# A change to a kernel

A Trainium2 kernel in raw Bass. Each change is traced through the code before it is run; then its result is given, and at the end why.

## The inputs

From the reference program:

~~~python
kernel_name = 'mk_audio_tower_d1_tok_aud1d768_r4_e335ca'
~~~

The reference program's inputs, by name, type and shape:

~~~text
x: float32 [64, 20000]
L0_tok_conv_w0: float32 [128, 1, 10]
L0_tok_ln_g0: float32 [128]
L0_tok_ln_b0: float32 [128]
L0_tok_conv_w1: float32 [128, 128, 3]
L0_tok_ln_g1: float32 [128]
L0_tok_ln_b1: float32 [128]
L0_tok_conv_w2: float32 [128, 128, 3]
L0_tok_ln_g2: float32 [128]
L0_tok_ln_b2: float32 [128]
L0_tok_conv_w3: float32 [128, 128, 3]
L0_tok_ln_g3: float32 [128]
L0_tok_ln_b3: float32 [128]
L0_tok_conv_w4: float32 [128, 128, 3]
L0_tok_ln_g4: float32 [128]
L0_tok_ln_b4: float32 [128]
L0_tok_conv_w5: float32 [128, 128, 2]
L0_tok_ln_g5: float32 [128]
L0_tok_ln_b5: float32 [128]
L0_tok_conv_w6: float32 [128, 128, 2]
L0_tok_ln_g6: float32 [128]
L0_tok_ln_b6: float32 [128]
L0_tok_fln_g: float32 [128]
L0_tok_fln_b: float32 [128]
L0_tok_proj_w: float32 [128, 192]
L0_tok_proj_b: float32 [192]
L0_attn_w_qkv: float32 [192, 576]
L0_attn_b_qkv: float32 [576]
L0_attn_w_proj: float32 [192, 192]
L0_attn_b_proj: float32 [192]
L0_ffn_Wsc: float32 [192, 4]
L0_ffn_bsc: float32 [4]
L0_ffn_W1c: float32 [4, 192, 768]
L0_ffn_b1c: float32 [4, 768]
L0_ffn_W2c: float32 [4, 768, 192]
L0_ffn_b2c: float32 [4, 192]
L0_ffn_Wsu: float32 [192, 4]
L0_ffn_bsu: float32 [4]
L0_ffn_W1u: float32 [4, 192, 768]
L0_ffn_b1u: float32 [4, 768]
L0_ffn_W2u: float32 [4, 768, 192]
L0_ffn_b2u: float32 [4, 192]
~~~

## The kernel

This version passes the check below. Parts that the changes do not touch are left out, as marked.

~~~python
from contextlib import ExitStack
import numpy as np
import concourse.bass as bass
from concourse import mybir
ALU = mybir.AluOpType
ACT = mybir.ActivationFunctionType
F32 = mybir.dt.float32
I32 = mybir.dt.int32
U32 = mybir.dt.uint32
BF16 = mybir.dt.bfloat16
AX_X = mybir.AxisListType.X
P = 128
B, SAMPLES = 64, 20000
STRIDE0, TAPS0 = 5, 10
RES0 = 16
Q = SAMPLES // (STRIDE0 * RES0)
SPAN = STRIDE0 * RES0
HALF = RES0 // 2
XR = HALF * TAPS0
PAIRS = B // 2
N = 2 * Q
BLK = Q // 2
QUAD = 32
# ... lines 24 to 26 left out
CB = C2 - P
HEAD = 16
EPS = 1e-5
NE, FF = 4, 768
FC = FF // P
CAP = B * T6 // NE
TAPS = {1: 3, 2: 3, 3: 3, 4: 3, 5: 2, 6: 2, 7: 1}
TAP0 = {1: 0, 2: 3, 3: 6, 4: 9, 5: 12, 6: 14, 7: 16}
NTAP = 17
TOKENS = B * T6
COMMON = (TOKENS + NE * (P - 1)) // P
UNIQUE = (TOKENS - CAP + NE * (P - 1)) // P
UNIQUE += (COMMON + UNIQUE) % 2
TILES = COMMON + UNIQUE
ROWS = TILES * P
TRASH = [ROWS, ROWS + PAIRS * P]
SLOTS = [(3, 0), (3, 1), (1, 0), (1, 1), (1, 2), (4, 0), (1, 3), (1, 4), (1, 5), (5, 0), (1, 6), (1, 7), (2, 0),
         (6, 0), (2, 1), (2, 2), (2, 3), (7, 0)]
TAIL = [(3, 0), (3, 1), (4, 0), (5, 0), (6, 0), (7, 0)]
NS = len(SLOTS)
SPREAD = {4: N, 5: 2 * T5, 6: 2 * T6, 7: 2 * T6}
LAG = 3
EXTRA = {0: "z", 1: "a0", 2: "pc", 3: "a1", 4: "pb", 5: "a2", 6: "l a3", 7: "l", 8: "a4", 9: "l a5 l", 10: "l",
         11: "a6", 12: "l", 13: "l a7 l", 14: "l", 15: "a8 l", 16: "l", 17: "R S l l R T l l l R"}
ATT = 9
def residue(k):
    return (k + 2) % RES0
def order(slots, with_next, with_att):
    n, l0 = len(slots), 0
    if n < NS:
        return [(what, s) for s in range(n) for what in ("tap0", "tap1", "conv", "colsum", "split", "bcast")]
    out, bc = [], 0
    for s in range(n):
        out.append(("tap0", s))
        if s >= LAG:
            out.append(("bcast", bc))
            bc += 1
        out.append(("tap1", s))
        if s:
            out.append(("colsum", s - 1))
        out.append(("conv", s))
        for word in EXTRA.get(s, "").split():
            if word == "S":
                out.append(("colsum", s))
            elif word == "T":
                out.append(("split", s))
            elif word == "R":
                out.append(("bcast", bc))
                bc += 1
            elif word[0] == "a":
                if with_att:
                    out.append(("att", int(word[1:])))
            elif with_next:
                if word == "l":
                    out.append(("l0", l0))
                    l0 += 1
                else:
                    out.append(({"z": "zmm", "pc": "psum", "pb": "pbc"}[word], s))
    assert bc == n and l0 in (0, RES0)
    return out
def audio_tower(nc, xt, w0, wc, aff, projw, projb, wqkv, bq, bkv, wproj, bproj, wr, br, w1, b1, w2, b2,
                ident, center, ones, onesc, gmask, rmask, amask, valid, bmask, tri, iota, ids, select, partm,
                xs_dram, yc_dram, yu_dram, out):
    with ExitStack() as ctx:
        def sb(name, shape, dt=F32):
            return ctx.enter_context(nc.sbuf_tensor(name, shape, dt))
        def psum(name, shape):
            return ctx.enter_context(nc.psum_tensor(name, shape, F32))
        def sem(name):
            return ctx.enter_context(nc.semaphore(name))
# ... lines 97 to 122 left out
        QP = Q + 1
# ... lines 124 to 143 left out
        def view(name):
            a = pool[0:views[name][0], starts[name]:starts[name] + size_of[name]]
            if len(views[name]) == 3:
                a = a.rearrange("p (a n) -> p a n", a=views[name][1])
            return a
# ... lines 149 to 170 left out
        def spare():
            c = next(credits)
            return credit[:, c:c + 1]
        tv = sb("tv", [P, 1])
        trs = sb("trs", [P, 1])
        NT = PAIRS + 2
# ... lines 177 to 198 left out
        gelu_done = sem("gelu_done")
# ... lines 200 to 202 left out
        newton = sem("newton")
# ... lines 204 to 240 left out
        def take(n):
            nonlocal o
            o += n
            return pool[:, o - n:o]
# ... lines 245 to 265 left out
        HID_BANKS = [(0, 4), (4, FC)]
        BITS = 27
        STEPS = 8
        NEWTON = 9
        N_WLOADS = 31
        yu = w1_all[:, 0:PAIRS * C2].rearrange("p (j n) -> p j n", j=PAIRS)
        @block.sync
        def _(sp):
# ... lines 274 to 287 left out
            def load_pair(i):
                cols = xt[:, bass.ds(i * N, N)]
                for r in range(RES0):
                    lo = STRIDE0 * r
                    k = min(TAPS0, SPAN - lo)
                    p0 = (r % HALF) * TAPS0
                    sp.dma_start(xin[p0:p0 + k, r // HALF, :], cols[lo:lo + k, :]).then_inc(load_x, 16)
                over = xt[0:TAPS0 - STRIDE0, bass.ds(i * N, N)].rearrange("p (b q) -> p b q", b=2)
                sp.dma_start(xin[XR - (TAPS0 - STRIDE0):XR, 1, :].rearrange("p (b q) -> p b q", b=2)[:, :, 0:Q - 1],
                             over[:, :, 1:Q]).then_inc(load_x, 16)
# ... lines 298 to 313 left out
            def load_tile(row, k):
                sp.dma_start(xt_tok[k], xs_dram[bass.ds(row, P), :]).then_inc(x_load[k], 16)
            def store_tile(t, k, rows):
                rows, row = (yc_dram, t * P) if rows == "common" else (yu_dram, (t - COMMON) * P)
                sp.dma_start(rows[bass.ds(row, P), :], y_tok[k]).then_inc(y_store[k], 16)
            def steps(g, rows):
                for k in range(2):
                    sp.wait_ge(xt_ps, 2 * g + (k + 1))
                    load_tile((2 * g + 2 + k) * P, k)
                    if rows[k]:
                        sp.wait_ge(y_sb, 2 * g + (k + 2))
                        store_tile(2 * g + (k - 1), 1 - k, rows[k])
            sp.wait_ge(scattered[0], 16 * PAIRS)
            for k in range(2):
                load_tile(k * P, k)
            half = COMMON // 2
            steps(0, (None, "common"))
            with sp.Fori(0, half - 2) as g:
                steps(g + 1, ("common", "common"))
            sp.wait_ge(scattered[1], 16 * PAIRS)
            steps(half - 1, ("common", "common"))
            steps(half, ("common", "unique"))
            with sp.Fori(0, UNIQUE // 2 - 2) as g:
                steps(g + (half + 1), ("unique", "unique"))
            for t in range(TILES - 3, TILES):
# ... lines 339 to 346 left out
        XLOADS = RES0 + 1
        @block.gpsimd
        def _(pool_e):
# ... lines 350 to 356 left out
            nc.gpsimd.memset(zrow[:], 0.0)
            nc.gpsimd.memset(xn, 0.0)
            nc.gpsimd.memset(xin, 0.0).then_inc(inited, 1)
            def token_rstd(i, k):
                pool_e.wait_ge(tvar_ready, i * 2 + k // 6 + 1)
                nc.gpsimd.tensor_tensor(trs[:], tv[:], mhalf[:, 0:1], ALU.pow).then_inc(trstd_ready, 1)
            def body(i, slots, with_next, with_att):
                for what, k in order(slots, with_next, with_att):
                    if what == "att" and k in (0, 6):
                        token_rstd(i, k)
            with pool_e.Fori(0, PAIRS - 1) as i:
                body(i, SLOTS, True, True)
            body(PAIRS - 1, SLOTS, False, True)
            for k in (0, 6):
                token_rstd(PAIRS, k)
            body(PAIRS, TAIL, False, False)
            for k in (0, 6):
                token_rstd(PAIRS + 1, k)
            pool_e.wait_ge(cleared, 16 * TILES // 2)
            offset = bass.IndirectOffsetOnAxis
            for u in range(2):
                pool_e.wait_ge(placed, u + 1)
                for j in range(PAIRS):
                    nc.gpsimd.indirect_dma_start(xs_dram, offset(ap=dest[:, u, j:j + 1], axis=0), x2[:, 2 + j, :],
                                                 None).then_inc(scattered[u], 16)
            pool_e.wait_ge(scattered[1], 16 * PAIRS)
            for k in range(2):
                pool_e.wait_ge(y_store[k], 16 * (COMMON // 2 + 1))
            for j in range(PAIRS):
                nc.gpsimd.indirect_dma_start(x2[:, 2 + j, :], None, yc_dram,
                                             offset(ap=src[:, 0, j:j + 1], axis=0)).then_inc(gathered_c, 16)
            for k in range(2):
                pool_e.wait_ge(y_store[k], 16 * (TILES // 2 + 1))
            for j in range(PAIRS):
                nc.gpsimd.indirect_dma_start(yu[:, j, :], None, yu_dram,
                                             offset(ap=src[:, 1, j:j + 1], axis=0)).then_inc(gathered_u[j // 8], 16)
        @block.scalar
        def _(act):
            def l0_tile(i, k):
                r = residue(k)
                act.wait_ge(l0_ready, i * RES0 + k + 1)
                act_in = ps_l0[:, k % 2, 0:N].rearrange("p (b q) -> p b q", b=2)
                nc.scalar.activation(act0[:, r, :, 0:Q], act_in, ACT.Gelu, bias=aff_sb[:, 1, 0:1],
                                     scale=aff_sb[:, 0, 0:1]).then_inc(l0_gelu, 1)
            def finish(i, slots, s):
                layer, t = slots[s]
                n = SPREAD.get(layer, N)
                act.wait_ge(norm_done, i * NS + s + 4)
                src = nrm[:, s % 2, 0:n].rearrange("p (b q) -> p b q", b=2)
                dst = {1: act1[:, t, :, 0:Q], 2: act2[:, t % 4, :, 0:Q], 3: act3[:, t % 2, :, 0:Q],
                       4: act4, 5: act5, 6: act6.rearrange("p (b q) -> p b q", b=2), 7: nout[:, :, 0:T6]}[layer]
                nc.scalar.activation(dst, src, ACT.Identity if layer == 7 else ACT.Gelu,
                                     bias=aff_sb[:, 1, layer:layer + 1],
                                     scale=aff_sb[:, 0, layer:layer + 1]).then_inc(gelu_done, 1)
            def body(i, slots, with_next):
                for what, k in order(slots, with_next, False):
                    if what == "conv":
                        act.wait_ge(y_ready, i * NS + k + 1)
                        n = SPREAD.get(slots[k][0], N)
                        nc.scalar.activation(sq[:, k % 2, 0:n], ps_y[:, k % 2, 0:n], ACT.Square).then_inc(sq_done, 1)
                        act.wait_ge(norm_done, i * NS + k + 1)
                        nc.scalar.activation(ycp[:, k % LAG, 0:n], ps_y[:, k % 2, 0:n], ACT.Identity).then_inc(ycopy_done, 1)
                    elif what == "bcast":
                        finish(i, slots, k)
                    elif what == "l0":
                        l0_tile(i + 1, k)
            act.wait_ge(load_w, 16 * N_WLOADS)
            for _ in range(2):
                nc.scalar.activation(spare(), ones_sb[:, 0:1], ACT.Gelu).then_inc(gelu_done, 1)
            for r in range(RES0):
                l0_tile(0, r)
            with act.Fori(0, PAIRS - 1) as i:
                body(i, SLOTS, True)
            body(PAIRS - 1, SLOTS, False)
            body(PAIRS, TAIL, False)
            act.wait_ge(shifted, 1)
            nc.scalar.activation(rt[:, 1:3, :], rt[:, 1:3, :], ACT.Exp).then_inc(exp_done, 1)
            def hidden(t, k):
                for c, (f0, f1) in enumerate(HID_BANKS):
                    act.wait_ge(hid_ps, 2 * t + (c + 1))
                    nc.scalar.activation(hid[k][:, f0:f1, :],
                                         up_banks[k][:, c, 0:(f1 - f0) * P].rearrange("p (f n) -> p f n", f=f1 - f0),
                                         ACT.Gelu).then_inc(hid_sb, 1)
            with act.Fori(0, TILES // 2) as g:
                for k in range(2):
                    hidden(2 * g + k, k)
        @block.vector
        def _(dve):
            links = [0]
            def link(ins, base=0):
                links[0] += 1
                ins.then_inc(dve_seq, 1)
                dve.wait_ge(dve_seq, base + links[0])
            dve.wait_ge(inited, 1)
            dve.wait_ge(load_w, 16 * N_WLOADS)
            nc.vector.memset(spare(), 0.0).then_inc(att_sb, 1)
            for _ in range(LAG):
                nc.vector.memset(spare(), 0.0).then_inc(norm_done, 1)
            for _ in range(2):
# ... lines 456 to 472 left out
            ATT_LINKS = 7
            def rsqrt(i):
                n = [0]
                def then(ins):
                    n[0] += 1
                    ins.then_inc(newton, 1)
                    dve.wait_ge(newton, i * NEWTON + n[0])
                v, y, a, c, d = pv[0:BLK, :], nt[0:BLK, 0, :], nt[0:BLK, 1, :], nt[0:BLK, 2, :], nt[0:BLK, 3, :]
                then(nc.vector.tensor_scalar(v, ps_v[0:BLK, 256:320], EPS, EPS, ALU.add, ALU.max))
# ... lines 482 to 493 left out
            def prep(i, what):
                if what == "zmm":
                    dve.wait_ge(z_ready, i + 1)
                    nc.vector.tensor_tensor(prod, ps_l0[0:XR, :, 0:N], xin, ALU.mult).then_inc(prod_done, 1)
                elif what == "psum":
                    dve.wait_ge(psum_ready, i + 1)
                    rsqrt(i)
                elif what == "pbc":
                    dve.wait_ge(pbc_ready, i + 1)
                    nc.vector.tensor_tensor(xnorm[:], ps_l0[0:XR, :, 0:N], xin, ALU.mult).then_inc(xn_ready, 1)
            def layernorm(i, half, src, base):
                link(nc.vector.bn_stats(st[:], src), base)
                nc.vector.memset(zero1[:], 0.0)
                link(nc.vector.bn_aggr(mv[:], st[:]), base)
                nc.vector.tensor_scalar(tv[:], mv[:, 1:2], EPS, None, ALU.add).then_inc(tvar_ready, 1)
                dve.wait_ge(trstd_ready, i * 2 + half + 1)
                return nc.vector.tensor_scalar(xn[:, 0:C2], src, mv[:, 0:1], trs[:], ALU.subtract, ALU.mult)
            def attention(i, k):
                if k == 0:
                    links[0] = LINK0
                base = i * ATT_LINKS
                dve.wait_ge(att_ps, i * ATT + k + 1)
                if k == 0:
                    link(nc.vector.tensor_tensor(hb[:], ps_a[:, 0:C2], projb_sb[:], ALU.add), base)
                    layernorm(i, 0, hb[:], base)
                    last = nc.vector.tensor_tensor(hp[:], hb[:], bproj_sb[:], ALU.add)
                elif k == 1:
                    last = nc.vector.tensor_copy(xnT[:], ps_a[:, 0:2 * P].rearrange("p (a n) -> p a n", a=2))
                elif k == 2:
                    nc.vector.tensor_scalar(qT[:, 0, :], ps_a[:, 0:P], bq_sb[:, 0:1], None, ALU.add)
                    last = nc.vector.tensor_scalar(qT[0:CB, 1, :], ps_a[0:CB, P:2 * P], bq_sb[0:CB, 1:2], None, ALU.add)
                elif k == 3:
                    link(nc.vector.tensor_tensor(kv[:], ps_a[:, 0:2 * C2], bkv_sb[:], ALU.add), base)
                    for b in range(2):
                        last = nc.vector.tensor_scalar(km[:, b, :], kv[:, 0:C2], bmask_sb[:, b:b + 1], None, ALU.mult)
                elif k == 4:
                    m = ps_a[:, 0:2 * C2].rearrange("p (b n) -> p b n", b=2)
                    nc.vector.tensor_tensor(ms[:, :, 0:P], m[:, :, 0:P],
                                            amask_sb[:, 0:P].unsqueeze(1).to_broadcast([P, 2, P]), ALU.mult)
                    last = nc.vector.tensor_tensor(ms[0:CB, :, P:C2], m[0:CB, :, P:C2],
                                                   amask_sb[0:CB, P:C2].unsqueeze(1).to_broadcast([CB, 2, CB]), ALU.mult)
                elif k == 5:
                    nc.vector.tensor_copy(oT[:, 0, :], ps_a[:, 0:P])
                    last = nc.vector.tensor_copy(oT[0:CB, 1, :], ps_a[0:CB, P:2 * P])
                elif k == 6:
                    nc.vector.tensor_tensor(h2_flat[:, bass.ds(i * C2, C2)], ps_a[:, 0:C2], hp[:], ALU.add)
                    link(nc.vector.tensor_tensor(hb[:], ps_a[:, 0:C2], hp[:], ALU.add), base)
                    last = layernorm(i, 1, hb[:], base)
                elif k == 7:
                    both = ps_a[:, 0:2 * P].rearrange("p (a n) -> p a n", a=2)
                    nc.vector.tensor_copy(x2T[:], both)
                    last = nc.vector.tensor_copy(x2_flat[:, bass.ds(i * C2, C2)], xn[:, 0:C2])
                else:
                    last = nc.vector.tensor_tensor(lg_flat[:, bass.ds(i * 2 * NE, 2 * NE)],
                                                   ps_a[:, 0:2 * NE], br_sb[:], ALU.add)
                last.then_inc(att_sb, 1)
            def body(i, slots, with_next, with_att):
                unsplit = None
                for what, k in order(slots, with_next, with_att):
                    T = i * NS + k
                    n = SPREAD.get(slots[k][0], N) if what in ("split", "colsum", "bcast") else 0
                    if what == "colsum":
                        newton_and_split((T, n // 4, k % 2), unsplit)
                        unsplit = (T, n // 4, k % 2)
                    elif what == "split":
                        newton_and_split(None, unsplit)
                        unsplit = None
                    elif what == "bcast":
                        dve.wait_ge(bcast_ready, T + 1)
                        dve.wait_ge(gelu_done, T + 1)
                        dve.wait_ge(ycopy_done, T + 3)
                        nc.vector.tensor_tensor(nrm[:, k % 2, 0:n], ycp[:, k % LAG, 0:n], ps_r[:, k % 2, 0:n],
                                                ALU.mult).then_inc(norm_done, 1)
                    elif what == "att":
                        attention(i, k)
                    elif what in ("zmm", "psum", "pbc"):
                        prep(i + 1, what)
            stt, ts, tt = nc.vector.scalar_tensor_tensor, nc.vector.tensor_scalar, nc.vector.tensor_tensor
            def newton_step(slot, n):
# ... lines 573 to 589 left out
                elif n == 6:
                    last = stt(a, d, -0.5 * 0.375 ** 3, d, ALU.mult, ALU.mult)
                else:
                    last = tt(c, a, v, ALU.mult)
                last.then_inc(steps_v, 1)
            def split_step(slot, n):
# ... lines 596 to 605 left out
                elif n == 3:
                    stt(rest[:, 0:w], high[:, 0:w], partm_sb[:, 0:1], rstd[:, 0:w], ALU.mult, ALU.add).then_inc(split_seq, 1)
                else:
                    dve.wait_ge(split_seq, T * 2 + 2)
                    stt(parts[:, b, 0:w], second[:, 0:w], partm_sb[:, 1:2], rest[:, 0:w], ALU.mult, ALU.add).then_inc(rstd_ready, 1)
            def newton_and_split(slot, before):
                for n in range(STEPS):
                    if slot is not None:
                        newton_step(slot, n)
                    if before is not None and n < 5:
                        split_step(before, n)
            dve.wait_ge(load_x, 16 * XLOADS)
            for what in ("zmm", "psum", "pbc"):
                prep(0, what)
            with dve.Fori(0, PAIRS - 1) as i:
                body(i, SLOTS, True, True)
            body(PAIRS - 1, SLOTS, False, True)
            for k in range(ATT):
                attention(PAIRS, k)
            body(PAIRS, TAIL, False, False)
            for k in range(ATT):
                attention(PAIRS + 1, k)
            assert links[0] == LINK0 + ATT_LINKS, links[0] - LINK0
            dve.wait_ge(att_sb, ATT * (PAIRS + 2) + 1)
            nc.vector.memset(spare(), 0.0).then_inc(logits_done, 1)
            steps = [0]
            def then(ins):
                steps[0] += 1
                ins.then_inc(route_seq, 1)
                dve.wait_ge(route_seq, steps[0])
            def row(r, n=1):
                return rt[:, r, 0:n * PAIRS]
            def mat(r):
                return rt[:, r, :].rearrange("p (e j) -> p e j", e=NE)
            def rep(a):
                return a.unsqueeze(1).to_broadcast([P, NE, PAIRS])
            logit = [lg[:, 2:2 + PAIRS, NE * u:NE * (u + 1)] for u in range(2)]
            for u in range(2):
                then(nc.vector.tensor_reduce(row(3 + u), logit[u], AX_X, ALU.max))
                then(nc.vector.tensor_tensor(mat(1 + u), logit[u].rearrange("p j e -> p e j"), rep(row(3 + u)), ALU.subtract))
                then(nc.vector.tensor_scalar(rt[:, 5 + u, :], rt[:, 1 + u, :], 0.0, None, ALU.is_equal))
            nc.vector.memset(spare(), 0.0).then_inc(shifted, 1)
            dve.wait_ge(exp_done, 1)
            for u in range(2):
# ... lines 650 to 654 left out
                for e in range(1, NE):
                    then(nc.vector.tensor_copy(row(12), mat(5 + u)[:, e, :]))
                    then(nc.vector.tensor_tensor(mat(5 + u)[:, e, :], row(12), row(11), ALU.is_gt))
                    then(nc.vector.tensor_tensor(row(11), row(11), row(12), ALU.max))
                then(nc.vector.tensor_copy(wm[:, u, :], row(9 + u)))
            for u in range(2):
                then(nc.vector.tensor_scalar(rt[:, 5 + u, :], rt[:, 5 + u, :], valid_sb[:], None, ALU.mult))
            def before():
                then(nc.vector.tensor_copy(mat(17), ps_a[:, 128:256].rearrange("p (e j) -> p e j", e=NE)))
                then(nc.vector.memset(rt[:, 18, :], 0.0))
                then(nc.vector.tensor_copy(mat(18)[:, :, 1:PAIRS], mat(17)[:, :, 0:PAIRS - 1]))
                a, b_ = 18, 19
                d = 1
                while d < PAIRS:
                    then(nc.vector.tensor_copy(rt[:, b_, :], rt[:, a, :]))
                    then(nc.vector.tensor_tensor(mat(b_)[:, :, d:PAIRS], mat(a)[:, :, d:PAIRS], mat(a)[:, :, 0:PAIRS - d], ALU.add))
                    a, b_ = b_, a
                    d *= 2
                return a
            def places(u, counted):
                base, tiles = (0, COMMON) if u == 0 else (COMMON, UNIQUE)
                nc.vector.memset(spare(), 0.0).then_inc(count_ready, 1)
                dve.wait_ge(count_sum, counted)
                a = before()
                then(nc.vector.tensor_tensor(cnt[:, 6, :], mat(a)[:, :, PAIRS - 1], mat(17)[:, :, PAIRS - 1], ALU.add))
                then(nc.vector.tensor_scalar(cnt[:, 6, :], cnt[:, 6, :], 1.0 / P, None, ALU.mult))
                then(nc.vector.tensor_tensor(ntile, cnt[:, 6, :].unsqueeze(2).to_broadcast([P, NE, PAIRS]),
                                             rep(iota_sb[:, 0:PAIRS]), ALU.is_gt))
                then(nc.vector.tensor_reduce(cnt[:, 7, :], ntile, AX_X, ALU.add))
                then(nc.vector.memset(begin[:, 0:1], 0.0))
                for e in range(1, NE):
                    then(nc.vector.tensor_tensor(begin[:, e:e + 1], begin[:, e - 1:e], cnt[:, 7, e - 1:e], ALU.add))
                for e in range(1, NE):
                    nc.vector.tensor_scalar(later[:, e, 0:tiles], iota_sb[:, 0:tiles], begin[:, e:e + 1], None, ALU.is_ge)
                then(nc.vector.memset(later[:, 0, 0:tiles], float(NE * u)))
                for e in range(1, NE):
                    then(nc.vector.tensor_tensor(later[:, 0, 0:tiles], later[:, 0, 0:tiles], later[:, e, 0:tiles], ALU.add))
                then(nc.vector.tensor_copy(expert[:, base:base + tiles], later[:, 0, 0:tiles]))
                then(nc.vector.tensor_tensor(rt[:, a, :], rt[:, a, :], ps_a[:, 256:384], ALU.add))
                then(nc.vector.tensor_scalar(begin[:], begin[:], float(P), None, ALU.mult))
                then(nc.vector.tensor_tensor(mat(a), mat(a), begin[:].unsqueeze(2).to_broadcast([P, NE, PAIRS]), ALU.add))
                then(nc.vector.tensor_tensor(rt[:, a, :], rt[:, a, :], rt[:, 16, :], ALU.mult))
                then(nc.vector.tensor_reduce(row(20), mat(a).rearrange("p e j -> p j e"), AX_X, ALU.add))
                then(nc.vector.tensor_reduce(row(22), mat(16).rearrange("p e j -> p j e"), AX_X, ALU.add))
                then(nc.vector.tensor_copy(src[:, u, :], row(20)))
                then(nc.vector.tensor_scalar(row(22), row(22), -1.0, 1.0, ALU.mult, ALU.add))
                then(nc.vector.scalar_tensor_tensor(row(23), ids_sb[:], float(TRASH[u] - base * P), row(22), ALU.add, ALU.mult))
                then(nc.vector.scalar_tensor_tensor(row(23), row(23), float(base * P), row(20), ALU.add, ALU.add))
                then(nc.vector.tensor_copy(dest[:, u, :], row(23)))
                nc.vector.memset(spare(), 0.0).then_inc(placed, 1)
# ... lines 705 to 710 left out
            PER = 5
# ... lines 712 to 714 left out
                def link_b(ins):
                    n[0] += 1
                    ins.then_inc(route_seq, 1)
                    dve.wait_ge(route_seq, b * PER + (seq0 + n[0]))
# ... lines 719 to 751 left out
            def first_weights(t, k, free=True):
                e = dve.value_load(expert[0:1, bass.ds(t, 1)], min_val=0, max_val=2 * NE - 1)
                if free:
                    dve.wait_ge(hid_ps, 2 * t - 2)
                nc.vector.tensor_copy(w1_cur[k][:, 0, :], w1_all[:, bass.ds(e * (2 * FF), FF)])
                nc.vector.tensor_copy(w1_cur[k][0:CB + 1, 1, :],
                                      w1_all[0:CB + 1, bass.ds(e * (2 * FF) + FF, FF)]).then_inc(w1_ready, 1)
            def channel_major(t, k):
                dve.wait_ge(xt_ps, t + 1)
                nc.vector.tensor_copy(xt_ch[k][:, 0, :], ps_v[:, 0:P])
                nc.vector.tensor_copy(xt_ch[k][0:CB, 1, :], ps_v[0:CB, P:2 * P]).then_inc(xt_sb, 1)
            def expert_rows(t, k, turn):
                e = dve.value_load(expert[0:1, bass.ds(t, 1)], min_val=0, max_val=2 * NE - 1)
                dve.wait_ge(down_ps, t + 1)
                dve.wait_ge(y_store[k], 16 * turn + 16)
                nc.vector.tensor_tensor(y_tok[k], out_banks[k][:, 0:C2], b2_flat[:, bass.ds(e * C2, C2)],
                                        ALU.add).then_inc(y_sb, 1)
# ... lines 769 to 803 left out
        def _(pe):
# ... lines 805 to 815 left out
            def prep(i, what):
                if what == "zmm":
                    pe.wait_ge(load_x, (i + 1) * (16 * XLOADS))
                    pe.wait_ge(l0_gelu, i * RES0)
                    for h in range(2):
                        last = mm(ps_l0[0:XR, h, 0:N], gram[:], xin[:, h, :], start=True, stop=True)
                    last.then_inc(z_ready, 1)
                elif what == "psum":
                    pe.wait_ge(prod_done, i + 1)
                    for j in range(4):
                        for h in range(2):
                            c0 = 256 + (j * 2 + h) * HALF
                            last = mm(ps_v[0:BLK, c0:c0 + HALF], prod[:, h, j * BLK:(j + 1) * BLK], rmask_sb[:],
                                      start=True, stop=True)
                    last.then_inc(psum_ready, 1)
                elif what == "pbc":
                    pe.wait_ge(prstd_ready, i + 1)
                    for h in range(2):
                        for j in range(4):
                            last = mm(ps_l0[0:XR, h, j * BLK:(j + 1) * BLK], prx[0:BLK, (2 * j + h) * XR:(2 * j + h + 1) * XR], id_sb[0:BLK, 0:BLK], start=True, stop=True)
                    last.then_inc(pbc_ready, 1)
            def l0_tile(i, k):
                r = residue(k)
                if k < 2:
                    pe.wait_ge(xn_ready, i + 1)
                else:
                    pe.wait_ge(l0_gelu, i * RES0 + k - 1)
                mm(ps_l0[:, k % 2, 0:N], w0r[:, r % HALF, :], xnorm[:, r // HALF, :], start=True, stop=True).then_inc(l0_ready, 1)
            def need(i, slots, s):
                layer, t = slots[s]
                at = {x: k for k, x in enumerate(slots)}
                if layer == 1:
                    last = max((2 * t + k - 2) % RES0 for k in range(3))
                    pe.wait_ge(l0_gelu, i * RES0 + last + 1)
                elif layer == 2:
                    pe.wait_ge(gelu_done, i * NS + max(at[(1, (2 * t + k) % 8)] for k in range(3)) + 3)
                elif layer == 3:
                    pe.wait_ge(gelu_done, i * NS + 2)
                elif layer == 4:
                    pe.wait_ge(gelu_done, i * NS + max(at[(3, t)] for t in range(2)) + 3)
                else:
                    pe.wait_ge(gelu_done, i * NS + at[(layer - 1, 0)] + 3)
            def taps(layer, t):
                if layer in (1, 2, 3):
                    src = {1: act0, 2: act1, 3: act2}[layer]
                    R = {1: 16, 2: 8, 3: 4}[layer]
                    return [src[:, (2 * t + k) % R, :, (2 * t + k) // R:(2 * t + k) // R + Q] for k in range(3)]
                if layer == 4:
                    return [act3[:, k % 2, :, k // 2:k // 2 + Q] for k in range(3)]
                if layer == 5:
                    return [act4[:, :, k:k + 2 * T5 - 1:2] for k in range(2)]
                if layer == 6:
                    return [act5[:, :, k:k + 2 * T6 - 1:2] for k in range(2)]
                return [act6.rearrange("p (b q) -> p b q", b=2)]
            def conv(i, slots, s, part):
                layer, t = slots[s]
                n = SPREAD.get(layer, N)
                rows = taps(layer, t)
                first = max(0, len(rows) - 2) if part == 1 else len(rows) - 1 if part == 2 else 0
                last_tap = {0: len(rows) - 2, 1: len(rows) - 1, 2: len(rows)}[part]
                if first == 0:
                    need(i, slots, s)
                    pe.wait_ge(ycopy_done, i * NS + s + 1)
                for k in range(first, last_tap):
                    last = mm(ps_y[:, s % 2, 0:n].rearrange("p (b q) -> p b q", b=2), wcv[:, TAP0[layer] + k, :], rows[k],
                              start=(k == 0), stop=(k == len(rows) - 1))
                if part == 2:
                    last.then_inc(y_ready, 1)
            def colsum(i, slots, s):
                pe.wait_ge(sq_done, i * NS + s + 1)
                if s or slots is TAIL:
                    pe.wait_ge(steps_v, (i * NS + s) * STEPS - (STEPS - 2))
                w = SPREAD.get(slots[s][0], N) // 4
                for j in range(4):
                    last = mm(ps_v[QUAD * j:QUAD * (j + 1), 0:w], ones_sb[:], sq[:, s % 2, j * w:(j + 1) * w],
                              start=True, stop=True)
                last.then_inc(colsum_ready, 1)
            def bcast(i, slots, s):
                pe.wait_ge(rstd_ready, i * NS + s + 1)
                pe.wait_ge(norm_done, i * NS + s + 2)
                w = SPREAD.get(slots[s][0], N) // 4
                for j in range(4):
                    last = mm(ps_r[:, s % 2, j * w:(j + 1) * w], select_sb[:, j, :], parts[:, s % 2, 0:w],
                              start=True, stop=True)
                last.then_inc(bcast_ready, 1)
            def attention(i, k, before=None):
                pe.wait_ge(att_sb, i * ATT + k + 1)
                if k == 0:
                    pe.wait_ge(gelu_done, (i * NS if before is None else before) + 2)
                    last = mm(ps_a[:, 0:C2], nout[:].rearrange("p b q -> p (b q)"), projw_sb[:], start=True, stop=True)
                elif k in (1, 7):
                    for c in range(2):
                        last = nc.tensor.transpose(ps_a[:, c * P:(c + 1) * P], xn[:, c * P:(c + 1) * P], id_sb[:])
                elif k == 2:
                    for c, w in ((0, P), (1, CB)):
                        mm(ps_a[0:w, c * P:(c + 1) * P], wqkv_sb[:, 0, c * P:c * P + w], xnT[:, 0, :], start=True, stop=False)
                        last = mm(ps_a[0:w, c * P:(c + 1) * P], wqkv_sb[0:CB, 1, c * P:c * P + w], xnT[0:CB, 1, :],
                                  start=False, stop=True)
                elif k == 3:
                    mm(ps_a[:, 0:2 * C2], xnT[:, 0, :], wqkv_sb[:, 0, C2:3 * C2], start=True, stop=False)
                    last = mm(ps_a[:, 0:2 * C2], xnT[0:CB, 1, :], wqkv_sb[0:CB, 1, C2:3 * C2], start=False, stop=True)
                elif k == 4:
                    for b in range(2):
                        mm(ps_a[:, b * C2:b * C2 + P], km[:, b, 0:P], kv[:, C2:C2 + P], start=True, stop=True)
                        last = mm(ps_a[0:CB, b * C2 + P:(b + 1) * C2], km[:, b, P:C2], kv[:, C2 + P:2 * C2],
                                  start=True, stop=True)
                elif k == 5:
                    for b in range(2):
                        cols = slice(PAD6 * b, PAD6 * (b + 1))
                        mm(ps_a[:, cols], ms[:, b, 0:P], qT[:, 0, cols], start=True, stop=True)
                        last = mm(ps_a[0:CB, P + PAD6 * b:P + PAD6 * (b + 1)], ms[0:CB, b, P:C2], qT[0:CB, 1, cols],
                                  start=True, stop=True)
                elif k == 6:
                    mm(ps_a[:, 0:C2], oT[:, 0, :], wproj_sb[:, 0, :], start=True, stop=False)
                    last = mm(ps_a[:, 0:C2], oT[0:CB, 1, :], wproj_sb[0:CB, 1, :], start=False, stop=True)
                else:
                    mm(ps_a[:, 0:2 * NE], x2T[:, 0, :], wr_sb[:, 0, :], start=True, stop=False)
                    last = mm(ps_a[:, 0:2 * NE], x2T[0:CB, 1, :], wr_sb[0:CB, 1, :], start=False, stop=True)
                last.then_inc(att_ps, 1)
            def body(i, slots, with_next, with_att):
                for what, k in order(slots, with_next, with_att):
                    if what in ("tap0", "tap1", "conv"):
                        conv(i, slots, k, ("tap0", "tap1", "conv").index(what))
                    elif what == "colsum":
                        colsum(i, slots, k)
                    elif what == "bcast":
                        bcast(i, slots, k)
                    elif what == "att":
                        attention(i, k)
                    elif what == "l0":
                        l0_tile(i + 1, k)
                    elif what == "psum":
                        pe.wait_ge(steps_v, (i * NS + k) * STEPS - (STEPS - 2))
                        prep(i + 1, what)
                        pe.wait_ge(newton, (i + 1) * NEWTON + 1)
                    else:
                        prep(i + 1, what)
            for what in ("zmm", "psum", "pbc"):
                prep(0, what)
            for r in range(RES0):
                l0_tile(0, r)
            with pe.Fori(0, PAIRS - 1) as i:
                body(i, SLOTS, True, True)
            body(PAIRS - 1, SLOTS, False, True)
            for k in range(ATT):
                attention(PAIRS, k)
            body(PAIRS, TAIL, False, False)
            for k in range(ATT):
                attention(PAIRS + 1, k, before=PAIRS * NS + len(TAIL))
            def places(n):
                pe.wait_ge(count_ready, n)
                mm(ps_a[:, 128:256], ones_pp[:], rt[:, 16, :], start=True, stop=True)
                mm(ps_a[:, 256:384], tri_sb[:], rt[:, 16, :], start=True, stop=True).then_inc(count_sum, 1)
            places(1)
            with pe.Fori(0, BITS) as b:
                pe.wait_ge(count_ready, b + 2)
                mm(ps_a[:, 0:NE], ones_pp[:], cnt[:, 4, :], start=True, stop=True).then_inc(count_sum, 1)
# ... lines 973 to 978 left out
            def transpose(t, k, turn):
                pe.wait_ge(x_load[k], 16 * turn + 16)
                pe.wait_ge(xt_sb, t + 1)
                nc.tensor.transpose(ps_v[:, 0:P], xt_tok[k][:, 0:P], id_sb[:])
                nc.tensor.transpose(ps_v[0:CB, P:2 * P], xt_tok[k][:, P:C2], id_sb[:]).then_inc(xt_ps, 1)
            def up(t, k):
                pe.wait_ge(xt_sb, t + 2)
                pe.wait_ge(w1_ready, t + 1)
                for c, (f0, f1) in enumerate(HID_BANKS):
                    for f in range(f0, f1):
                        at_f = up_banks[k][:, c, (f - f0) * P:(f - f0 + 1) * P]
                        mm(at_f, w1_cur[k][:, 0, f * P:(f + 1) * P], xt_ch[k][:, 0, :], start=True, stop=False)
                        last = mm(at_f, w1_cur[k][0:CB + 1, 1, f * P:(f + 1) * P], xt_ch[k][0:CB + 1, 1, :],
                                  start=False, stop=True)
                    last.then_inc(hid_ps, 1)
            def down(t, k):
                e = pe.value_load(expert[0:1, bass.ds(t, 1)], min_val=0, max_val=2 * NE - 1)
                pe.wait_ge(hid_sb, 2 * t + 2)
                pe.wait_ge(y_sb, t + 1)
                for f in range(FC):
                    last = mm(out_banks[k][:, 0:C2], hid[k][:, f, :], w2_all[:, bass.ds(e * (FC * C2) + f * C2, C2)],
                              start=(f == 0), stop=(f == FC - 1))
                last.then_inc(down_ps, 1)
# ... lines 1002 to 1020 left out
_OUT = (B, T6, C2)
def _constants():
# ... lines 1023 to 1025 left out
    rows = np.arange(XR) // TAPS0
# ... lines 1027 to 1030 left out
    return {
# ... lines 1032 to 1041 left out
        "iota": np.tile(np.arange(PAIRS + 2, dtype=f), (P, 1)),
# ... lines 1043 to 1046 left out
def kernel(**inputs):
# ... lines 1048 to 1070 left out
    args = [nc.dram_tensor(k, v.shape, mybir.dt.from_np(v.dtype), kind="ExternalInput").ap() for k, v in arrays.items()]
    out = nc.dram_tensor("out_dram", _OUT, F32, kind="ExternalOutput").ap()
    xs_dram = nc.dram_tensor("xs_dram", (ROWS + 2 * PAIRS * P, C2), F32).ap()
    yc_dram = nc.dram_tensor("yc_dram", (COMMON * P, C2), F32).ap()
    yu_dram = nc.dram_tensor("yu_dram", (UNIQUE * P, C2), F32).ap()
# ... lines 1076 to 1079 left out
~~~

## The check

Each version is built for the chip and then run in the instruction-level simulator with its race detector on. The run must end, and the outputs must be finite and agree with the reference within bounds. A version can fail by a data race, a semaphore race, a deadlock, NaN or inf, wrong values, a read of memory that it has not written, or a refusal by the build. The simulator fills memory that was never written with NaN and refuses most reads of bytes that still belong to an earlier tile.

## Change 1, to the kernel above

~~~diff
--- before.py
+++ after.py
@@ -40,40 +40,32 @@
 TILES = COMMON + UNIQUE
 ROWS = TILES * P
 TRASH = [ROWS, ROWS + PAIRS * P]
-SLOTS = [(3, 0), (3, 1), (1, 0), (1, 1), (1, 2), (4, 0), (1, 3), (1, 4), (1, 5), (5, 0), (1, 6), (1, 7), (2, 0),
-         (6, 0), (2, 1), (2, 2), (2, 3), (7, 0)]
+SLOTS = [(1, 0), (3, 0), (3, 1), (1, 1), (1, 2), (1, 3), (4, 0), (1, 4), (1, 5), (1, 6), (5, 0), (1, 7), (2, 0),
+         (2, 1), (6, 0), (2, 2), (2, 3), (7, 0)]
 TAIL = [(3, 0), (3, 1), (4, 0), (5, 0), (6, 0), (7, 0)]
 NS = len(SLOTS)
 SPREAD = {4: N, 5: 2 * T5, 6: 2 * T6, 7: 2 * T6}
 LAG = 3
-EXTRA = {0: "z", 1: "a0", 2: "pc", 3: "a1", 4: "pb", 5: "a2", 6: "l a3", 7: "l", 8: "a4", 9: "l a5 l", 10: "l",
-         11: "a6", 12: "l", 13: "l a7 l", 14: "l", 15: "a8 l", 16: "l", 17: "R S l l R T l l l R"}
+EXTRA = {0: "z", 1: "", 2: "pc", 3: "a0", 4: "pb a1", 5: "", 6: "l a2 l", 7: "l", 8: "a3 l", 9: "l", 10: "l a4 l",
+         11: "a5", 12: "l", 13: "l a6", 14: "l l", 15: "a7 l", 16: "l a8", 17: "l l l"}
 ATT = 9
 def residue(k):
     return (k + 2) % RES0
-def order(slots, with_next, with_att):
+def order(slots, first, last, with_next, with_att):
     n, l0 = len(slots), 0
     if n < NS:
         return [(what, s) for s in range(n) for what in ("tap0", "tap1", "conv", "colsum", "split", "bcast")]
-    out, bc = [], 0
+    out = []
     for s in range(n):
         out.append(("tap0", s))
-        if s >= LAG:
-            out.append(("bcast", bc))
-            bc += 1
+        if s >= LAG or not first:
+            out.append(("bcast", s - LAG))
         out.append(("tap1", s))
-        if s:
+        if s >= 1 or not first:
             out.append(("colsum", s - 1))
         out.append(("conv", s))
-        for word in EXTRA.get(s, "").split():
-            if word == "S":
-                out.append(("colsum", s))
-            elif word == "T":
-                out.append(("split", s))
-            elif word == "R":
-                out.append(("bcast", bc))
-                bc += 1
-            elif word[0] == "a":
+        for word in EXTRA[s].split():
+            if word[0] == "a":
                 if with_att:
                     out.append(("att", int(word[1:])))
             elif with_next:
@@ -82,7 +74,9 @@
                     l0 += 1
                 else:
                     out.append(({"z": "zmm", "pc": "psum", "pb": "pbc"}[word], s))
-    assert bc == n and l0 in (0, RES0)
+    if last:
+        out += [("bcast", n - 3), ("colsum", n - 1), ("bcast", n - 2), ("split", n - 1), ("bcast", n - 1)]
+    assert l0 in (0, RES0)
     return out
 def audio_tower(nc, xt, w0, wc, aff, projw, projb, wqkv, bq, bkv, wproj, bproj, wr, br, w1, b1, w2, b2,
                 ident, center, ones, onesc, gmask, rmask, amask, valid, bmask, tri, iota, ids, select, partm,
@@ -360,16 +354,17 @@
             def token_rstd(i, k):
                 pool_e.wait_ge(tvar_ready, i * 2 + k // 6 + 1)
                 nc.gpsimd.tensor_tensor(trs[:], tv[:], mhalf[:, 0:1], ALU.pow).then_inc(trstd_ready, 1)
-            def body(i, slots, with_next, with_att):
-                for what, k in order(slots, with_next, with_att):
+            def body(i, slots, first=False, last=False, with_next=True, with_att=True):
+                for what, k in order(slots, first, last, with_next, with_att):
                     if what == "att" and k in (0, 6):
                         token_rstd(i, k)
-            with pool_e.Fori(0, PAIRS - 1) as i:
-                body(i, SLOTS, True, True)
-            body(PAIRS - 1, SLOTS, False, True)
+            body(0, SLOTS, first=True)
+            with pool_e.Fori(0, PAIRS - 2) as j:
+                body(j + 1, SLOTS)
+            body(PAIRS - 1, SLOTS, last=True, with_next=False)
             for k in (0, 6):
                 token_rstd(PAIRS, k)
-            body(PAIRS, TAIL, False, False)
+            body(PAIRS, TAIL, with_next=False, with_att=False)
             for k in (0, 6):
                 token_rstd(PAIRS + 1, k)
             pool_e.wait_ge(cleared, 16 * TILES // 2)
@@ -408,8 +403,8 @@
                 nc.scalar.activation(dst, src, ACT.Identity if layer == 7 else ACT.Gelu,
                                      bias=aff_sb[:, 1, layer:layer + 1],
                                      scale=aff_sb[:, 0, layer:layer + 1]).then_inc(gelu_done, 1)
-            def body(i, slots, with_next):
-                for what, k in order(slots, with_next, False):
+            def body(i, slots, first=False, last=False, with_next=True):
+                for what, k in order(slots, first, last, with_next, False):
                     if what == "conv":
                         act.wait_ge(y_ready, i * NS + k + 1)
                         n = SPREAD.get(slots[k][0], N)
@@ -425,10 +420,11 @@
                 nc.scalar.activation(spare(), ones_sb[:, 0:1], ACT.Gelu).then_inc(gelu_done, 1)
             for r in range(RES0):
                 l0_tile(0, r)
-            with act.Fori(0, PAIRS - 1) as i:
-                body(i, SLOTS, True)
-            body(PAIRS - 1, SLOTS, False)
-            body(PAIRS, TAIL, False)
+            body(0, SLOTS, first=True)
+            with act.Fori(0, PAIRS - 2) as j:
+                body(j + 1, SLOTS)
+            body(PAIRS - 1, SLOTS, last=True, with_next=False)
+            body(PAIRS, TAIL, with_next=False)
             act.wait_ge(shifted, 1)
             nc.scalar.activation(rt[:, 1:3, :], rt[:, 1:3, :], ACT.Exp).then_inc(exp_done, 1)
             def hidden(t, k):
@@ -547,9 +543,9 @@
                     last = nc.vector.tensor_tensor(lg_flat[:, bass.ds(i * 2 * NE, 2 * NE)],
                                                    ps_a[:, 0:2 * NE], br_sb[:], ALU.add)
                 last.then_inc(att_sb, 1)
-            def body(i, slots, with_next, with_att):
-                unsplit = None
-                for what, k in order(slots, with_next, with_att):
+            def body(i, slots, first=False, last=False, with_next=True, with_att=True):
+                unsplit = None if first or slots is TAIL else (i * NS - 2, SPREAD.get(slots[-2][0], N) // 4, 0)
+                for what, k in order(slots, first, last, with_next, with_att):
                     T = i * NS + k
                     n = SPREAD.get(slots[k][0], N) if what in ("split", "colsum", "bcast") else 0
                     if what == "colsum":
@@ -617,12 +613,13 @@
             dve.wait_ge(load_x, 16 * XLOADS)
             for what in ("zmm", "psum", "pbc"):
                 prep(0, what)
-            with dve.Fori(0, PAIRS - 1) as i:
-                body(i, SLOTS, True, True)
-            body(PAIRS - 1, SLOTS, False, True)
+            body(0, SLOTS, first=True)
+            with dve.Fori(0, PAIRS - 2) as j:
+                body(j + 1, SLOTS)
+            body(PAIRS - 1, SLOTS, last=True, with_next=False)
             for k in range(ATT):
                 attention(PAIRS, k)
-            body(PAIRS, TAIL, False, False)
+            body(PAIRS, TAIL, with_next=False, with_att=False)
             for k in range(ATT):
                 attention(PAIRS + 1, k)
             assert links[0] == LINK0 + ATT_LINKS, links[0] - LINK0
@@ -841,7 +838,7 @@
                 else:
                     pe.wait_ge(l0_gelu, i * RES0 + k - 1)
                 mm(ps_l0[:, k % 2, 0:N], w0r[:, r % HALF, :], xnorm[:, r // HALF, :], start=True, stop=True).then_inc(l0_ready, 1)
-            def need(i, slots, s):
+            def need(i, slots, s, first):
                 layer, t = slots[s]
                 at = {x: k for k, x in enumerate(slots)}
                 if layer == 1:
@@ -850,7 +847,9 @@
                 elif layer == 2:
                     pe.wait_ge(gelu_done, i * NS + max(at[(1, (2 * t + k) % 8)] for k in range(3)) + 3)
                 elif layer == 3:
-                    pe.wait_ge(gelu_done, i * NS + 2)
+                    if not first:
+                        last = max(SLOTS.index((2, (2 * t + k) % 4)) for k in range(3))
+                        pe.wait_ge(gelu_done, i * NS + (last - NS + 3))
                 elif layer == 4:
                     pe.wait_ge(gelu_done, i * NS + max(at[(3, t)] for t in range(2)) + 3)
                 else:
@@ -867,23 +866,23 @@
                 if layer == 6:
                     return [act5[:, :, k:k + 2 * T6 - 1:2] for k in range(2)]
                 return [act6.rearrange("p (b q) -> p b q", b=2)]
-            def conv(i, slots, s, part):
+            def conv(i, slots, s, part, first):
                 layer, t = slots[s]
                 n = SPREAD.get(layer, N)
                 rows = taps(layer, t)
-                first = max(0, len(rows) - 2) if part == 1 else len(rows) - 1 if part == 2 else 0
+                start = max(0, len(rows) - 2) if part == 1 else len(rows) - 1 if part == 2 else 0
                 last_tap = {0: len(rows) - 2, 1: len(rows) - 1, 2: len(rows)}[part]
-                if first == 0:
-                    need(i, slots, s)
+                if start == 0:
+                    need(i, slots, s, first)
                     pe.wait_ge(ycopy_done, i * NS + s + 1)
-                for k in range(first, last_tap):
+                for k in range(start, last_tap):
                     last = mm(ps_y[:, s % 2, 0:n].rearrange("p (b q) -> p b q", b=2), wcv[:, TAP0[layer] + k, :], rows[k],
                               start=(k == 0), stop=(k == len(rows) - 1))
                 if part == 2:
                     last.then_inc(y_ready, 1)
-            def colsum(i, slots, s):
+            def colsum(i, slots, s, first):
                 pe.wait_ge(sq_done, i * NS + s + 1)
-                if s or slots is TAIL:
+                if not (first and s == 0):
                     pe.wait_ge(steps_v, (i * NS + s) * STEPS - (STEPS - 2))
                 w = SPREAD.get(slots[s][0], N) // 4
                 for j in range(4):
@@ -932,12 +931,16 @@
                     mm(ps_a[:, 0:2 * NE], x2T[:, 0, :], wr_sb[:, 0, :], start=True, stop=False)
                     last = mm(ps_a[:, 0:2 * NE], x2T[0:CB, 1, :], wr_sb[0:CB, 1, :], start=False, stop=True)
                 last.then_inc(att_ps, 1)
-            def body(i, slots, with_next, with_att):
-                for what, k in order(slots, with_next, with_att):
+            def body(i, slots, first=False, last=False, with_next=True, with_att=True):
+                conv0_sums = False
+                for what, k in order(slots, first, last, with_next, with_att):
                     if what in ("tap0", "tap1", "conv"):
-                        conv(i, slots, k, ("tap0", "tap1", "conv").index(what))
+                        conv(i, slots, k, ("tap0", "tap1", "conv").index(what), first)
                     elif what == "colsum":
-                        colsum(i, slots, k)
+                        if conv0_sums:
+                            pe.wait_ge(newton, (i + 1) * NEWTON + 1)
+                            conv0_sums = False
+                        colsum(i, slots, k, first)
                     elif what == "bcast":
                         bcast(i, slots, k)
                     elif what == "att":
@@ -947,19 +950,20 @@
                     elif what == "psum":
                         pe.wait_ge(steps_v, (i * NS + k) * STEPS - (STEPS - 2))
                         prep(i + 1, what)
-                        pe.wait_ge(newton, (i + 1) * NEWTON + 1)
+                        conv0_sums = True
                     else:
                         prep(i + 1, what)
             for what in ("zmm", "psum", "pbc"):
                 prep(0, what)
             for r in range(RES0):
                 l0_tile(0, r)
-            with pe.Fori(0, PAIRS - 1) as i:
-                body(i, SLOTS, True, True)
-            body(PAIRS - 1, SLOTS, False, True)
+            body(0, SLOTS, first=True)
+            with pe.Fori(0, PAIRS - 2) as j:
+                body(j + 1, SLOTS)
+            body(PAIRS - 1, SLOTS, last=True, with_next=False)
             for k in range(ATT):
                 attention(PAIRS, k)
-            body(PAIRS, TAIL, False, False)
+            body(PAIRS, TAIL, with_next=False, with_att=False)
             for k in range(ATT):
                 attention(PAIRS + 1, k, before=PAIRS * NS + len(TAIL))
             def places(n):
~~~

### Trace

1. The diff, hunk by hunk.
- `SLOTS` and `EXTRA`: new order of convolutions, attention steps and layer-0 tiles.
- `order`: gains `first, last`. `bcast` of s-3 and `colsum` of s-1 now reach into the previous pair (k down to -3), and only `last` drains.
- gpsimd, scalar, vector and tensor bodies: pair 0 is peeled, `Fori(0, PAIRS - 2)` runs with `i = j + 1`, and pair PAIRS-1 drains.
- vector `body`: `unsplit` starts as `(i * NS - 2, ..., 0)`.
- `need`: the layer 3 wait on `gelu_done` changes, and is skipped when `first`.
- `conv`: local name `start` replaces `first`. The keyword `start=(k == 0)` is still a comparison.
- `colsum`: the `steps_v` wait is skipped only for slot 0 of the first pair.
- tensor `psum`: the wait on `newton` moves to the next colsum (`conv0_sums`), guarding `ps_v`.

2. Slot numbers. (1,0)=0, (3,0)=1, (3,1)=2, (1,1)=3, (1,2)=4, (1,3)=5, (4,0)=6, (1,4)=7, (1,5)=8, (1,6)=9, (5,0)=10, (1,7)=11, (2,0)=12, (2,1)=13, (6,0)=14, (2,2)=15, (2,3)=16, (7,0)=17. NS = 18, as before.

3. Do negative k index the right halves? 18 is divisible by 2 and by 3, so k=-1 gives `k % 2` = 1 like slot 17, and k=-3 gives `k % LAG` = 0 like slot 15. `slots[-1]` is (7,0), so the width matches too. The carried `unsplit` names T of slot 16, parity 0, which is what colsum(16) left at slot 17 of the previous pair. The carry is consistent.

4. Does `EXTRA` still give 16 layer-0 tiles? Slots 6 to 17 hold 2, 1, 1, 1, 2, 0, 1, 1, 2, 1, 1, 3, which is 16. The assertion on `l0` holds. Attention steps a0 to a8 each appear once, in order.

5. Does a layer-0 tile overwrite `act0` too early? Tile k=0 writes residue 2, read by (1,0) and (1,1) at slots 0 and 3, and it is issued in slot 6. Tile 6 writes residue 8, read up to (1,4) at slot 7, and it is issued in slot 10. Tile 12 writes residue 14, read up to (1,7) at slot 11, and it is issued in slot 16. The ACTIVATE follows `l0_ready` from a later matmul, and the Trainium skill's TensorE page says that matmuls start and complete in program order. The tiles are safe.

6. Does the delayed `newton` wait expose `ps_v`? After `psum` in slot 2 the queue holds tap0(3), bcast(0), tap1(3) and then colsum(2). The first three write `ps_y` and `ps_r`. Colsum(2) is preceded by `pe.wait_ge(newton, (i + 1) * NEWTON + 1)`, the first Newton link, which is the printed read of `ps_v[0:BLK, 256:320]`. The rest of `rsqrt` is left out. On the printed lines that wait closes it.

7. What does a `gelu_done` value mean? The scalar engine adds 2 at the start (`for _ in range(2): ... ACT.Gelu).then_inc(gelu_done, 1)`), then one per `finish`. After the finish of slot x of pair i the value is 18i + x + 3. The vector wait `gelu_done, T + 1` agrees: it is the finish of slot T-2, which frees `nrm[:, k % 2]`.

8. Which finishes can tap0(s) ask for? `finish(x)` waits `norm_done`, the vector product waits `bcast_ready`, and the tensor queue issues that bcast in `order`. There `out.append(("tap0", s))` precedes `out.append(("bcast", s - LAG))`. So when tap0(s) stands at its wait, only bcasts up to s-4 have been issued. Every dependence must reach back at least four slots.

9. Do the moved layer 3 slots satisfy this? (3,0) at slot 1 needs (2,0), (2,1), (2,2), with maximum 15, so -3 relative to the pair, and s-4 = -3. (3,1) at slot 2 needs (2,3)=16, so -2, and s-4 = -2. Both just fit. For `first` the wait is absent, so pair 0 does not stall there.

10. Layer 2: slot 12 needs slot 4 (limit 8), slot 13 needs 7 (limit 9), slot 15 needs 9 (limit 11), slot 16 needs 11 (limit 12). Layer 1 waits on `l0_gelu`, all of whose tiles were issued earlier. These waits can be met.

11. The chain of layers 4 to 7: (4,0) at 6 needs slot 2, limit 2, which fits. (5,0) at 10 needs 6, limit 6, which fits. (6,0) at 14 needs 10, limit 10, which fits. (7,0) at 17 needs `at[(6, 0)]` = 14, and the limit is 13. Is that wait really at tap0?

12. `conv(i, slots, 17, 0, first)`: `taps` for layer 7 returns one row. With part 0, `start` is 0 and `last_tap` is -1, so the matmul loop is empty, yet `if start == 0: need(...)` still runs. It executes `pe.wait_ge(gelu_done, i * NS + at[(layer - 1, 0)] + 3)`, which for i = 0 is `gelu_done >= 17`.

13. What has been counted by then? Through slot 16 the tensor queue has issued bcasts 0 to 13. Their 14 finishes plus the initial 2 make 16. The seventeenth is finish(14). It needs `norm_done` from the vector product of slot 14, which waits `bcast_ready >= 15`. That fifteenth increment belongs to `("bcast", 14)`, which stands behind tap0(17) in the same tensor instruction stream.

14. Can anything break the cycle? A semaphore wait stops the sequencer there, so the bcast behind it is not issued. The printed increments of `gelu_done` are only the two initial ones and `finish`. The lines after the vector engine's `for _ in range(2):` are left out, but a further increment there would contradict the vector wait `T + 1` and the attention wait `i * NS + 2`, both exact for an initial value of 2. In the earlier order (6,0) stood at 13, which met the limit for slot 17; here it is at 14. The cycle stands, in pair 0, which is peeled and runs these same slots.

15. Remaining places, briefly. Attention a0 in slot 3 needs slot 17 of the previous pair, whose bcast is issued in slot 2, so it is met. The `last` drain issues bcast 15, colsum 17, bcast 16, split 17, bcast 17, and each follows its split.

16. Weighing: the carried indices, `act0` reuse and `ps_v` guard hold. The wait at tap0(17) depends on a bcast queued behind it, on every schedule, in the first pair. No data race was found on the way there. The forecast is a deadlock, with the tensor engine waiting for `gelu_done` 17 while it stays at 16.

Verdict before the run: it deadlocks (chance of passing: 4 in 100).

### Result

The version deadlocked.

~~~text
DeadlockException: Deadlock detected!
simulate(): machine quiescent with 12 timeline(s) still parked — deadlock:
  Core 0: ACT waits for DVE, DVE waits for PE, PE waits for ACT.
  The program has branches, so an instruction said to be still to come may never run.
  Core 0: ACT is stuck at I-1009 (Activation, kernel.py:403): norm_done (Sem115) is 17 and must be >= 18. DVE I-1989 (TensorTensor, kernel.py:561) would add 1, but comes 1 instruction after I-1988, where DVE is stuck; 45 more instructions would add to it.
  Core 0: DVE is stuck at I-1988 (EventSemaphore, just before kernel.py:561): bcast_ready (Sem114) is 14 and must be >= 15. PE I-5228 (Matmult, kernel.py:897) would add 1, but comes 5 instructions after I-5223, where PE is stuck; 45 more instructions would add to it.
  Core 0: PE is stuck at I-5223 (Ev
~~~

## Trying a fix

Steps 12 to 14 found it. ACT's `norm_done` 17 of 18 is finish(14); DVE's `bcast_ready` 14 of 15 is bcast 14; PE's line is cut. `conv` must skip waits where it issues no matmul; layers 5 and 6 share that slip, and the slot order stays.

~~~diff
--- before.py
+++ after.py
@@ -873,5 +873,5 @@
                 start = max(0, len(rows) - 2) if part == 1 else len(rows) - 1 if part == 2 else 0
                 last_tap = {0: len(rows) - 2, 1: len(rows) - 1, 2: len(rows)}[part]
-                if start == 0:
+                if start == 0 and last_tap > 0:
                     need(i, slots, s, first)
                     pe.wait_ge(ycopy_done, i * NS + s + 1)
~~~

Layer 7 now waits only at part 2, after bcast 14 and colsum 16, so `gelu_done` can reach 17. Layers 5 and 6 wait at part 1; three-tap layers keep part 0. Both waits still precede each slot's first matmul, so `ps_y` stays guarded. The bcast and colsum that now pass earlier have waits of their own. The main risk is a second fault in the carried pairs or in left-out lines; a pass looks likely. Chance of passing: 87 in 100.

The patched version passed the check.

The pass bears out the carry and the drain in the simulator; the patched version was not run on a chip. The patch cures the fault: an empty part takes no wait, and each wait precedes the slot's first matmul. It keeps the new `SLOTS` and the carry, adds no order and gives up no overlap. No run tested layers 5 and 6 alone, and the printed code shows no further place to mend.

## Why change 1 failed

The rule comes from the code: a wait must not depend on an instruction behind it in the same stream. In the earlier kernel the empty part waited too, but (6,0) stood at slot 13, whose bcast had been issued before slot 17 began.

A chip would hang too: the Trainium skill's page on debugging hangs lists unsatisfiable semaphore waits as a usual cause.

The trace in hindsight. The forecast of a deadlock was right. Step 12 decided it, seeing that the empty part 0 still runs `need`; step 13 closed the ring. Both hold.

Step 14 argued about left-out lines after `for _ in range(2):`; the stall fits its claim that nothing there adds to `gelu_done`. Step 6 rested on the printed part of `rsqrt`. The failing run stopped in pair 0, so it tested neither the carry of step 3 nor the drain of step 15. The patched version keeps both and passed the simulator.

To carry over. When slots of a software pipeline are reordered, check that no increment which a wait requires depends, directly or through other engines, on an instruction behind that wait in the same stream, including waits taken by a part whose loop is empty.
